# A change to a kernel

A Trainium2 kernel in raw Bass. Each change is traced through the code before it is run; then its result is given, and at the end why.

## The inputs

From the reference program:

~~~python
kernel_name = 'mk_gnn_resnorm_d4_gnn_r8_4e34e4'
~~~

The reference program's inputs, by name, type and shape:

~~~text
x: float32 [6250, 128]
src: int32 [106250]
dst: int32 [106250]
edge_type_2: int32 [106250]
edge_weight: float32 [106250]
L0_gnn_W1: float32 [128, 128]
L0_gnn_b1: float32 [128]
L0_gnn_W2: float32 [128, 128]
L0_gnn_b2: float32 [128]
L0_gnn_eps: float32 []
L0_gnn_gamma: float32 [128]
L0_gnn_beta: float32 [128]
L1_gnn_Wl0: float32 [128, 256]
L1_gnn_bl0: float32 [256]
L1_gnn_Wr0: float32 [128, 256]
L1_gnn_Wl1: float32 [256, 128]
L1_gnn_bl1: float32 [128]
L1_gnn_Wr1: float32 [256, 128]
L1_gnn_scale0: float32 []
L1_gnn_scale1: float32 []
L2_gnn_Wm: float32 [257, 128]
L2_gnn_bm: float32 [128]
L2_gnn_W1: float32 [256, 128]
L2_gnn_b1: float32 [128]
L2_gnn_W2: float32 [128, 128]
L2_gnn_b2: float32 [128]
L3_gnn_W_data: float32 [128, 128]
L3_gnn_b_data: float32 [128]
L3_gnn_W_control: float32 [128, 128]
L3_gnn_b_control: float32 [128]
L3_gnn_W_self: float32 [128, 128]
L3_gnn_b_self: float32 [128]
~~~

## The kernel

This version passes the check below. Parts that the changes do not touch are left out, as marked.

~~~python
from contextlib import ExitStack
import numpy as np
import concourse.bass as bass
from concourse import mybir
F32 = mybir.dt.float32
BF16 = mybir.dt.bfloat16
I32 = mybir.dt.int32
AX_X = mybir.AxisListType.X
ALU = mybir.AluOpType
ACT = mybir.ActivationFunctionType
P = 128
H = 128
H2 = 256
N = 6250
E = 106250
NT = -(-N // P)
NP = NT * P
N_ET = -(-E // P)
STEPS = N_ET + NT - 1
SC = -(-STEPS // P)
ROWS = SC * P
LAG = NT - 1
RING = 64
SLOT = 264
UP = 136
AHEAD = RING - LAG
GROUPS = (4,) * 11 + (3, 1, 1)
START = [sum(GROUPS[:g]) for g in range(len(GROUPS) + 1)]
NG = len(GROUPS)
GMAX = max(GROUPS)
OH_BATCH = 4
OH_RING = 3 * OH_BATCH
REGS = 8
# ... lines 34 to 39 left out
CH = 4
NCH = -(-N_ET // CH)
TURN, BACK = 2, 3
# ... lines 43 to 73 left out
REC_STEP, REC = 4, 64
WIN_EDGES = REC - REC_STEP + 1
PAIRS = NP // 4
SETS = 2 * -(-PAIRS // P)
# ... lines 78 to 93 left out
WSETS = SPANS + SETS
HALF_SETS = WSETS // 2
WINDOW_CHUNKS = ((0, HALF_SETS - SPANS), (HALF_SETS - SPANS, SETS))
# ... lines 97 to 102 stand in the diff
BATCH = 6
LEAD, REST = 4, 2
FIRST_STEPS = {"l3": SPAN + BATCH}
class Count:
    def __init__(self, sem):
        self.sem, self.n = sem, 0
    def up(self):
        self.n += 1
        return 1
# ... lines 112 to 131 left out
def region(buf, g, width, half=0):
    words = GMAX * H2 // (2 if g >= NG - 2 else 1)
    at0 = (words if g == NG - 1 else 0) + half * words // 2
# ... lines 135 to 164 left out
    order = [step for _, step in steps[:FIRST_STEPS.get(layer, 0)]]
# ... lines 166 to 171 left out
def dense_schedule(layer):
    stages, order = REGULAR[layer], product_order(layer)
    done = {j: n for n, (kind, j, q) in enumerate(order) if q == (SPAN if kind == "rows" else POS) - 1}
    late = [START[NG - 2], START[NG - 1]]
# ... lines 176 to 204 left out
def chunk_tiles(c):
    return range(c * CH, min((c + 1) * CH, N_ET))
class Plan:
    def __init__(self, k, layer, regular):
        self.k, self.layer, self.regular = k, layer, regular
# ... lines 210 to 217 left out
        self.before = LAYERS[:LAYERS.index(layer)]
# ... lines 219 to 224 left out
    def sem(self, stage):
        return self.k.sem(f"stage_{stage}")
# ... lines 227 to 237 left out
        if self.regular and layer in DENSE:
# ... lines 239 to 242 left out
    def landed(self, i):
        n = self.slots(self.layer)[0]
        slot = i % n
        earlier = sum(len(range(slot, self.slots(x)[1], self.slots(x)[0])) for x in self.before if slot < self.slots(x)[0])
        return self.k.gathered[slot], 16 * (earlier + i // n + 1)
# ... lines 248 to 265 left out
    T = k.nc.tensor
# ... lines 267 to 276 left out
def wait_landed(k, p, s):
    if s == 0 or p.newest(s) != p.newest(s - 1):
        k.nc.tensor.wait_ge(*p.landed(p.newest(s)))
def vector_one_hots(k, p, s, locs):
    V, n = k.nc.vector, min(OH_BATCH, STEPS - s)
# ... lines 282 to 285 left out
def vector_add(k, p, s, cols, n_banks):
    V = k.nc.vector
# ... lines 288 to 293 left out
    dst = k.ACC[:, bass.ds(V.snap(k.ve_regs[s % REGS], min_val=0, max_val=(NT - 1) * SLOT), cols)]
    V.tensor_tensor(dst, dst, place(s, k.bank[:n_banks], cols), ALU.add).then_inc(p.added, 1)
# ... lines 296 to 302 left out
def gpsimd_gathers(k, p, table, width, start):
    G = k.nc.gpsimd
    for i in range(start, N_ET):
        if i >= RING:
            G.wait_ge(p.product, p.last_step_of(i - RING) + 1)
        if i >= AHEAD:
            G.wait_ge(*p.landed(i - AHEAD))
        gather(k, p, i, table, width)
def gather(k, p, i, table, width, at=0):
    k.nc.gpsimd.indirect_dma_start(
        k.RG3[:, i % RING, at:at + width], None, table,
        bass.IndirectOffsetOnAxis(ap=k.SRC[:, i:i + 1], axis=0)).then_inc(p.landed(i)[0], 16)
def turn(k, g, src, width, banks, sem):
# ... lines 316 to 322 left out
def copy_out(k, g, dst, width, banks, sem):
    for b, lo in enumerate(range(0, GROUPS[g] * width, 512)):
# ... lines 325 to 327 left out
def copy_aux(k, g, banks, sem, dst=None):
    dst = k.AUX3[:, gslice(g), :] if dst is None else dst
# ... lines 330 to 344 left out
def vector_stats(k, p, g, src, stage):
    V, at0 = k.nc.vector, GMAX // 2 if g == NG - 1 else 0
    for q, j in enumerate(gtiles(g)):
        V.bn_stats(k.ST[:, at0 + q, :], src(j)).then_inc(k.order.sem, k.order.up())
# ... lines 349 to 356 left out
    V = k.nc.vector
# ... lines 358 to 365 left out
def scalar_squares(k, p, g, which, src, width, stage):
    A, n = k.nc.scalar, k.junk
    if k.squared:
        A.wait_ge(*k.squared)
    at0 = n.n
    for q, j in enumerate(gtiles(g)):
        if q >= 4:
            A.wait_ge(n.sem, at0 + q - 3)
# ... lines 374 to 386 left out
    V, o = k.nc.vector, k.order
# ... lines 388 to 393 left out
    V, o = k.nc.vector, k.order
# ... lines 395 to 404 left out
def store(k, p, what, g, dst, src, e=None):
# ... lines 406 to 408 left out
    e.dma_start(dst, src).then_inc(p.stored(what, g)[0], 16)
def tensor_l0(k, p):
    T = k.nc.tensor
    def node(stage, g):
# ... lines 413 to 417 left out
        elif stage == "first":
            T.wait_ge(*p.at("copy", g))
# ... lines 420 to 434 left out
    V, o = k.nc.vector, k.order
# ... lines 436 to 489 left out
    A = k.nc.scalar
# ... lines 491 to 529 left out
def tensor_l1a(k, p):
    T = k.nc.tensor
    def node(stage, g):
# ... lines 533 to 535 left out
        elif stage == "first":
            T.wait_ge(*p.at("copy", g))
# ... lines 538 to 557 left out
    V = k.nc.vector
# ... lines 559 to 609 left out
    A = k.nc.scalar
# ... lines 611 to 653 left out
    S = k.nc.sync
# ... lines 655 to 661 left out
def tensor_l1b(k, p):
    T = k.nc.tensor
    def node(stage, g):
# ... lines 665 to 667 left out
        elif stage == "first":
            T.wait_ge(*p.at("copy", g))
# ... lines 670 to 684 left out
    V = k.nc.vector
# ... lines 686 to 738 left out
    A = k.nc.scalar
# ... lines 740 to 774 left out
    S = k.nc.sync
# ... lines 776 to 785 left out
    rows = wide(region(k.HT, g, H2), H2)
    return ((rows[:, :, 0:H], k.ACCB3[:, gslice(g), 0:3 * H]),
            (rows[:, :, H:H2], wide(region(k.ZT, g, 3 * H // 2).bitcast(BF16), 3 * H)))
def store_messages(k, p, g, e):
    e.wait_ge(*p.at("lo", g))
    for n, (_, pieces) in enumerate(message_pieces(k, g)):
        store(k, p, ("l3", "l3b")[n], g, k.pieces["l3"].rearrange("(t p k) c -> k p t c", p=P, k=2)[n][:, gslice(g), :], pieces, e)
def tensor_l2(k, p):
    T = k.nc.tensor
    def node(stage, g):
# ... lines 796 to 798 left out
        elif stage == "first":
            T.wait_ge(*p.at("copy", g))
# ... lines 801 to 815 left out
    def newest_ready(s):
        if s == 0 or p.newest(s) // CH != p.newest(s - 1) // CH:
            T.wait_ge(k.sem("l2_back_copied"), p.newest(s) // CH + 1)
    def steps(which):
        for s in which:
            tensor_step(k, p, s, H + 1, 2, newest_ready)
# ... lines 822 to 832 stand in the diff
    for c in range(NCH):
        steps(k.slots[c][0])
        steps(k.slots[c][1])
# ... lines 836 to 841 left out
        for q in range(len(chunk_tiles(c))):
            t = T.transpose(k.bank[BACK][:, q * P:(q + 1) * P], k.SCAN[c % 2][:, q * P:(q + 1) * P], k.IDENT)
# ... lines 844 to 848 left out
def vector_l2(k, p):
    V, o = k.nc.vector, k.order
    def node(stage, g):
# ... lines 852 to 881 left out
        elif stage == "rest":
            V.wait_ge(*p.at("hi", g))
            for b, (rows, pieces) in enumerate(message_pieces(k, g)):
                t = V.tensor_tensor(rows, rows, pieces[:, :, 0:H], ALU.subtract)
            t.then_inc(p.sem(stage), 1)
        elif stage == "lo":
            V.wait_ge(*p.at("mid", g))
            for b, (rows, pieces) in enumerate(message_pieces(k, g)):
                t = V.tensor_tensor(pieces[:, :, 2 * H:3 * H], rows, pieces[:, :, H:2 * H], ALU.subtract)
            t.then_inc(p.sem(stage), 1)
    def steps(which):
        for s in which:
            vector_step(k, p, s, k.LOCEND, H + 1, 2)
# ... lines 895 to 901 stand in the diff
                                   ALU.add).then_inc(k.sem("l2_message"), 1)
    V.memset(k.ACC3[:, :, H:H + 1], 0.0).then_inc(k.sem("l2_acc_set"), 1)
    V.memset(k.RG3[:, :, H:H + 1], 1.0).then_inc(k.sem("l2_ones_set"), 1)
    for i in range(2 * CH):
        message(i)
    V.wait_ge(k.sem("l2_acc_set"), 1)
# ... lines 908 to 914 stand in the diff
            V.wait_ge(k.sem("l2_scanned"), c)
        V.tensor_tensor_scan(k.SCAN[c % 2][:, 0:n], k.MASK[:, c % 2, 0:n], k.bank[TURN][:, 0:n],
                             k.SCAN[(c - 1) % 2][:, 511:512] if c else -BIG, ALU.min,
                             ALU.max).then_inc(k.sem("l2_scanned"), 1)
        message((c + 2) * CH)
        steps(k.slots[c][0])
        message((c + 2) * CH + 1)
        steps(k.slots[c][1])
        message((c + 2) * CH + 2)
        steps(k.slots[c][2])
        message((c + 2) * CH + 3)
# ... lines 926 to 931 left out
def scalar_l2(k, p):
    A = k.nc.scalar
    def node(stage, g):
# ... lines 935 to 939 left out
        elif stage == "relu":
# ... lines 941 to 943 left out
            if before_group(g) >= 0 and p.regular:
                A.wait_ge(*p.at("lo", before_group(g)))
# ... lines 946 to 955 left out
        elif stage in ("hi", "mid"):
            A.wait_ge(*p.at("table" if stage == "hi" else "rest", g))
# ... lines 958 to 966 left out
    for c in range(NCH):
# ... lines 968 to 970 left out
        n, slot = len(chunk_tiles(c)), c * CH % RING
        A.wait_ge(k.sem("l2_back"), c + 1)
        if c * CH + CH > AHEAD:
            A.wait_ge(p.product, c * CH + CH - AHEAD)
        A.copy(k.RG3[:, slot:slot + n, 0:H], wide(k.bank[BACK][:, 0:n * P], P)).then_inc(k.sem("l2_back_copied"), 1)
        steps(k.slots[c][3])
    steps(k.slots[NCH][0])
    for stage, g in p.tail:
        node(stage, g)
        if stage == "lo":
            store_messages(k, p, g, A)
# ... lines 982 to 990 stand in the diff
    S = k.nc.sync
    def steps(which):
# ... lines 993 to 995 left out
    def node(stage, g):
        if stage == "table" and not p.regular:
            S.wait_ge(*p.at("table", g))
            store(k, p, "l3", g, table_rows(k.tab["l3"], g, 2), wide(region(k.HT, g, H2), H2))
        elif stage == "lo" and (stage, g) not in p.tail:
            store_messages(k, p, g, S)
    def load_mask(c):
        if c >= 2:
# ... lines 1004 to 1009 stand in the diff
        S.dma_start(k.SRCG[:], k.span3_dram).then_inc(k.sem("load_nodes"), 16)
    for c in range(NCH):
        if c + 2 < NCH:
            load_mask(c + 2)
        for which in k.slots[c]:
            steps(which)
    steps(k.slots[NCH][0])
    if not p.regular:
        for i in range(N_ET - AHEAD, N_ET):
            S.wait_ge(*p.landed(i))
# ... lines 1020 to 1035 left out
    T = k.nc.tensor
# ... lines 1037 to 1043 left out
    V = k.nc.vector
# ... lines 1045 to 1074 left out
    A = k.nc.scalar
# ... lines 1076 to 1090 left out
    S = k.nc.sync
# ... lines 1092 to 1107 left out
PIECE_CHUNKS = [(t, min(t + 4, NT)) for t in range(0, NT, 4)]
EARLY_PIECES = 7
def tensor_spans(k):
    T = k.nc.tensor
# ... lines 1112 to 1117 left out
    T, (first, last) = k.nc.tensor, TURNS[n]
# ... lines 1119 to 1127 left out
    V, o, n = k.nc.vector, k.order, len(MANY) * SPAN
# ... lines 1129 to 1143 left out
def vector_keys(k, n):
    V, o, (a, b) = k.nc.vector, k.order, WINDOW_CHUNKS[n]
    m = (b - a) * REC
    dst, src = k.RECW[n][:, :, 0:REC], k.RECW[n][:, :, REC:2 * REC]
# ... lines 1148 to 1154 left out
    V.tensor_scalar(low7, src, P - 1, None, ALU.bitwise_and).then_inc(k.sem("win_split"), 1)
# ... lines 1156 to 1158 left out
def scalar_cast(k, n):
    A, (a, b) = k.nc.scalar, WINDOW_CHUNKS[n]
    A.wait_ge(k.sem("win_split"), n + 1)
    A.copy(k.WTYP[:, a:b, :], wide(k.WTYPE[:, 0:(b - a) * REC], REC))
    A.copy(k.WSRC[:, a:b, :], wide(k.WLOW[:, 0:(b - a) * REC], REC)).then_inc(k.sem("win_cast"), 1)
def scalar_turned_table(k, n, which, bank):
    A, (first, last) = k.nc.scalar, TURNS[n]
    m, table = min(last * P, PAIRS) - first * P, (k.KT, k.ST16, k.KT1)[which]
    A.wait_ge(k.sem("win_turned"), 3 * n + which + 1)
    A.copy(table[:, first * P:first * P + m, :], bank[:, 0:m].unsqueeze(2).to_broadcast([P, m, 2])).then_inc(k.sem("win_copied"), 1)
def vector_piece(k, i):
    V, (a, b) = k.nc.vector, PIECE_CHUNKS[i]
    V.wait_ge(k.sem("x_hi"), i + 1)
    if i >= 3:
        V.wait_ge(k.sem("x_lo"), i - 2)
    V.tensor_tensor(k.R1[i % 3][:, 0:b - a, :], k.X[:, a:b, :], k.XP0[:, a:b, 0, :], ALU.subtract).then_inc(k.sem("x_rest"), 1)
def vector_last_piece(k, i):
    V, (a, b) = k.nc.vector, PIECE_CHUNKS[i]
    V.wait_ge(k.sem("x_mid"), i + 1)
    V.tensor_tensor(k.XP0[:, a:b, 2, :], k.R1[i % 3][:, 0:b - a, :], k.XP0[:, a:b, 1, :], ALU.subtract).then_inc(k.sem("x_lo"), 1)
# ... lines 1179 to 1184 left out
def scalar_middle_piece(k, i):
    A, (a, b) = k.nc.scalar, PIECE_CHUNKS[i]
    A.wait_ge(k.sem("x_rest"), i + 1)
    A.copy(k.XP0[:, a:b, 1, :], k.R1[i % 3][:, 0:b - a, :]).then_inc(k.sem("x_mid"), 1)
# ... lines 1189 to 1210 left out
    T, i = k.nc.tensor, p.from_matrix.index(j)
# ... lines 1212 to 1223 left out
        for n, (counts, rows) in enumerate(terms):
# ... lines 1225 to 1231 left out
def tensor_rows(k, p, j, t, own):
    T, i = k.nc.tensor, p.from_rows.index(j)
    s, width, bank = SPAN * i + t, H2 if p.layer == "l1b" else H, rows_bank(k, p, j)
# ... lines 1235 to 1248 left out
    T.wait_ge(*p.landed(s))
# ... lines 1250 to 1252 left out
    V, (i, t) = k.nc.vector, divmod(b * BATCH, SPAN)
# ... lines 1254 to 1266 left out
def gpsimd_rows(k, p, between=None):
    G, n = k.nc.gpsimd, SLOTS[p.layer]
    for i, j in enumerate(p.from_rows):
        for t in range(SPAN):
# ... lines 1271 to 1273 left out
            if s >= n:
                G.wait_ge(*p.stepped(s - n + 1))
            G.indirect_dma_start(k.rows[p.layer][s % n], None, k.pieces[p.layer],
                                 bass.IndirectOffsetOnAxis(ap=k.SRCG[:, at:at + 1], axis=0)).then_inc(p.landed(s)[0], 16)
# ... lines 1278 to 1289 left out
def store_pieces(k, p, g, table, pieces, what, e=None):
    (e or k.nc.sync).wait_ge(*p.at("lo", g))
    store(k, p, what, g, table_rows(table, g), pieces[:, gslice(g), :, :].rearrange("p t k c -> p t (k c)"), e)
def row_pieces_hi(k, p, g, dst, src, stage):
    k.nc.scalar.copy(dst, src).then_inc(p.sem(stage), 1)
def row_pieces_rest(k, p, g, dst, src, piece, stage):
    k.nc.vector.tensor_tensor(dst, src, piece, ALU.subtract).then_inc(p.sem(stage), 1)
def tensor_counts(k, i, u):
    T, unit, half = k.nc.tensor, UNITS * i + u, 2 * i + u // 4
# ... lines 1299 to 1308 left out
def dense_tensor_l0(k, p):
    T = k.nc.tensor
    def node(stage, g):
# ... lines 1312 to 1318 left out
        elif stage == "first":
            T.wait_ge(*p.at("copy", g))
# ... lines 1321 to 1340 left out
    for which in range(3):
# ... lines 1342 to 1345 left out
    T.wait_ge(k.sem("x_lo"), len(PIECE_CHUNKS))
# ... lines 1347 to 1366 left out
def dense_vector_l0(k, p):
    V, o = k.nc.vector, k.order
# ... lines 1369 to 1392 left out
    def places_out(late):
        V.wait_ge(k.sem("l0_places_turned"), 1 + late)
# ... lines 1395 to 1401 left out
    def sum_up(j):
        g, row = group_of(j), gbuf_row(k, 0, H)(j)
        V.wait_ge(*tile_done(p, j))
        if first_of_group(p, j) and g >= 2:
            V.wait_ge(*p.at("lo", buffer_before(g)))
            V.wait_ge(*p.at("mid", buffer_before(g)))
# ... lines 1408 to 1410 left out
    def node(stage, g):
# ... lines 1412 to 1451 left out
        elif stage == "rest":
            V.wait_ge(*p.at("hi", g))
            row_pieces_rest(k, p, g, aux, gbuf(k, g, 0, H), k.XB[:, gslice(g), 0, :], stage)
        elif stage == "lo":
            V.wait_ge(*p.at("mid", g))
# ... lines 1457 to 1493 left out
def dense_scalar_l0(k, p):
    A = k.nc.scalar
# ... lines 1496 to 1505 left out
    def node(stage, g):
# ... lines 1507 to 1509 left out
        elif stage == "relu":
            A.wait_ge(*p.at("first", g))
            if before_group(g) < 0:
                A.wait_ge(k.sem("park"), 16 * 3)
# ... lines 1514 to 1532 left out
        elif stage == "hi":
            A.wait_ge(*p.at("table", g))
            A.wait_ge(k.sem("store_x_pieces"), 16 * (len(PIECE_CHUNKS) + 2))
# ... lines 1536 to 1541 left out
    for i, (a, b) in enumerate(PIECE_CHUNKS):
        A.copy(k.XP0[:, a:b, 0, :], k.X[:, a:b, :]).then_inc(k.sem("x_hi"), 1)
# ... lines 1544 to 1549 left out
    for which in range(3):
# ... lines 1551 to 1553 left out
    A.wait_ge(k.sem("park"), 16 * 2)
# ... lines 1555 to 1569 left out
def dense_gpsimd_l0(k, p):
    G = k.nc.gpsimd
    def step_rows():
        G.wait_ge(*k.prepared("mask"))
# ... lines 1574 to 1578 left out
    G.wait_ge(k.sem("span_copied"), 1)
    G.wait_ge(k.sem("store_x_pieces"), 16 * len(PIECE_CHUNKS))
    gpsimd_rows(k, p, step_rows)
def dense_sync_l0(k, p):
    S = k.nc.sync
    S.wait_ge(*k.prepared("bases"))
    for n in range(2):
        S.dma_start(k.bases_dram[n].rearrange("(c p) -> c p", p=P), k.BROW2[:, n * P:(n + 1) * P]).then_inc(k.sem("park"), 16)
    S.wait_ge(k.sem("span_copied"), 2)
    S.dma_start(k.span3_dram, k.SPANT).then_inc(k.sem("load_spans"), 16)
    for i, (a, b) in enumerate(PIECE_CHUNKS):
        S.wait_ge(k.sem("x_lo"), i + 1)
        S.dma_start(k.pieces["l0"].rearrange("(t p) c -> p t c", p=P)[:, a:b, :],
                    k.XP0[:, a:b, :, :].rearrange("p t k c -> p t (k c)")).then_inc(k.sem("store_x_pieces"), 16)
    def prepared(n):
        if n == max(TURN_AT) + 2:
            S.wait_ge(k.sem("win_copied"), 3 * len(TURNS))
            S.dma_start(k.keys_dram[0], k.KT1.rearrange("p c d -> p (c d)")).then_inc(k.sem("store_x_pieces"), 16)
            S.dma_start(k.keys_dram[1], k.ST16.rearrange("p c d -> p (c d)")).then_inc(k.sem("store_x_pieces"), 16)
        if n == PLACES_AT + 8:
            S.wait_ge(k.sem("l0_places_copied"), 2)
            S.dma_start(k.loc_dram, k.LATER_NXT).then_inc(k.sem("park"), 16)
# ... lines 1601 to 1620 left out
def dense_tensor_l1a(k, p):
    T = k.nc.tensor
    def node(stage, g):
# ... lines 1624 to 1632 left out
        elif stage == "first":
            T.wait_ge(*p.at("copy", g))
# ... lines 1635 to 1644 left out
    for n, (kind, j, q) in enumerate(p.order):
# ... lines 1646 to 1648 left out
            tensor_sums(k, p, j, q, lambda i, s: [(slab(k, "l1a", i), k.XB[:, s, :, :].rearrange("p k c -> p (k c)"))])
        for stage, g in p.due.get(n, ()):
            node(stage, g)
    for stage, g in p.tail:
        node(stage, g)
def dense_vector_l1a(k, p):
    V = k.nc.vector
    def sum_up(j):
        g = group_of(j)
        V.wait_ge(*tile_done(p, j))
        if first_of_group(p, j) and g >= 2:
            V.wait_ge(*p.at("lo", buffer_before(g)))
        V.tensor_reduce(gbuf_row(k, 0, H)(j), sums_of(k, p, j), AX_X, ALU.add).then_inc(p.summed, 1)
    def node(stage, g):
# ... lines 1663 to 1696 left out
        elif stage == "rest":
            V.wait_ge(*p.at("hi", g))
# ... lines 1699 to 1706 left out
                                    wide(k.bank[low(g)[b]][:, 0:n * H], H), spread(k.bl1, n, H), ALU.add)
            t.then_inc(p.sem(stage), 1)
# ... lines 1709 to 1717 stand in the diff
        for stage, g in p.due.get(n, ()):
            node(stage, g)
    for stage, g in p.tail:
        node(stage, g)
def dense_scalar_l1a(k, p):
    A = k.nc.scalar
    def node(stage, g):
# ... lines 1725 to 1755 left out
        elif stage == "hi":
# ... lines 1757 to 1759 left out
            A.wait_ge(*p.at("hturn", g))
            copy_out(k, g, k.ZT, H2, banks_of(g), p.sem(stage))
# ... lines 1762 to 1768 stand in the diff
        node(stage, g)
        if stage == "lo":
# ... lines 1771 to 1774 left out
def dense_sync_l1a(k, p):
    S, ahead = k.nc.sync, len(k.slabs["l1a"])
    def node(stage, g):
# ... lines 1778 to 1780 left out
        elif stage == "lo":
            store_pieces(k, p, g, k.pieces["l1b"], k.XP1, "pieces1")
    def reload(i, h):
        if i + ahead < len(COUNTED):
# ... lines 1785 to 1791 stand in the diff
        if kind == "matrix" and q == 0 and j != COUNTED[0]:
            reload(COUNTED.index(j) - 1, 1)
# ... lines 1794 to 1800 left out
    for stage, g in p.tail:
        if stage != "lo":
            node(stage, g)
def tensor_typed_counts(k, i, u):
    T, unit, quarter = k.nc.tensor, UNITS * i + u, 4 * i + u // 2
# ... lines 1806 to 1816 left out
def dense_tensor_l1b(k, p):
    T = k.nc.tensor
    def node(stage, g):
# ... lines 1820 to 1824 left out
        elif stage == "first":
            T.wait_ge(*p.at("copy", g))
# ... lines 1827 to 1849 left out
    V = k.nc.vector
# ... lines 1851 to 1855 left out
        bank = rows_bank(k, p, j) if j in p.from_rows else k.bank[p.from_matrix.index(j) % N_SUMS]
# ... lines 1857 to 1910 left out
        for n, (dst, values, numbers) in enumerate(((k.TKEY, KEYS, k.IOTAB1), (k.TSRC, P, k.IOTAB))):
# ... lines 1912 to 1937 left out
    A = k.nc.scalar
# ... lines 1939 to 1983 left out
def dense_sync_l1b(k, p):
    S, ahead = k.nc.sync, len(k.slabs["l1b"])
# ... lines 1986 to 1990 left out
    def load_nodes(g):
        S.wait_ge(*p.stored("nodes", g))
        S.dma_start(k.ACC3[:, gslice(g), 0:H], k.nodes_dram[:, gslice(g), 0:H]).then_inc(k.sem("load_nodes"), 16)
        S.dma_start(k.AUX3[:, gslice(g), :], k.nodes_dram[:, gslice(g), H:H2]).then_inc(k.sem("load_nodes"), 16)
# ... lines 1995 to 2030 left out
    early = [g for stage, g in sum(p.due.values(), []) if stage == "table"]
    S.wait_ge(p.product, 2 * len(p.from_matrix))
# ... lines 2033 to 2039 stand in the diff
    for g in early:
# ... lines 2041 to 2047 stand in the diff
            load_nodes(g)
def load_messages(k, p, g):
    S = k.nc.sync
    S.wait_ge(*p.stored("l3", g))
    S.wait_ge(*p.stored("l3b", g))
    S.dma_start(k.YP[:, gslice(g), :], k.pieces["l3"].rearrange("(t p k) c -> p t (k c)", p=P, k=2)[:, gslice(g), :]).then_inc(
        k.sem("park"), 16)
def load_typed_slab(k, p, i, h):
    if i < len(TYPED):
        a, b = ((0, HALF), (HALF, NT))[h]
        for buf, dram in ((k.slabs["l3"], k.counts_dram[TYPED[i]]), (k.slabs1, k.typed_dram[i])):
            k.nc.sync.dma_start(buf[i % 2][:, a:b, :].rearrange("p s d -> p (s d)"),
                                dram[:, a * P:b * P]).then_inc(slab_landed(k, p, i, h)[0], 16)
# ... lines 2061 to 2064 left out
def dense_tensor_l3(k, p):
    T = k.nc.tensor
    def node(stage, g):
# ... lines 2068 to 2071 left out
        elif stage == "first":
            T.wait_ge(*p.at("copy", g))
            products(k, g, lambda q: blocks(k.ZT, g, q), [k.wst[:]], H, high(g), p.sem(stage))
    for n, (kind, j, q) in enumerate(p.order):
        if kind == "rows":
# ... lines 2077 to 2083 stand in the diff
            node(stage, g)
    for stage, g in p.tail:
        node(stage, g)
def dense_vector_l3(k, p):
    V, o = k.nc.vector, k.order
    def first_type(i, h):
# ... lines 2090 to 2094 left out
        t = V.tensor_tensor(both, both, k.slabs1[i % 2][:, a:b, :], ALU.subtract)
# ... lines 2096 to 2139 left out
def dense_scalar_l3(k, p):
    A = k.nc.scalar
    def node(stage, g):
        if stage == "copy":
# ... lines 2144 to 2151 left out
    for n in range(len(p.order)):
        for stage, g in p.due.get(n, ()):
            node(stage, g)
# ... lines 2155 to 2161 stand in the diff
    def output(g):
        S.wait_ge(*p.at("normalise", g))
        full = min(START[g + 1], N // P)
# ... lines 2165 to 2192 left out
def prep_gpsimd(k, a):
    G = k.nc.gpsimd
    G.wait_ge(k.load_dst.sem, k.load_dst.n)
    G.tensor_copy(k.IDB, k.IDENT)
    G.tensor_copy(k.IOTAB, k.IOTA)
    G.tensor_scalar(k.IOTAB1, k.IOTA, float(P), None, ALU.add).then_inc(k.sem("prep_numbers"), 1)
    G.wait_ge(*k.prepared("tile_index"))
    G.indirect_dma_start(k.BROWS, None, a["dst_rows"],
                         bass.IndirectOffsetOnAxis(ap=k.TKI, axis=0)).then_inc(k.sem("gather_boundary_rows"), 16)
    G.wait_ge(k.sem("win_starts"), 1)
# ... lines 2203 to 2205 left out
    for n, (first, last) in enumerate(WINDOW_CHUNKS):
        G.wait_ge(k.sem("win_starts"), n + 1)
# ... lines 2208 to 2211 left out
def prep_tensor(k, a):
    T = k.nc.tensor
# ... lines 2214 to 2239 left out
    T.transpose(k.bank[7][0:SC, 3 * P:4 * P], k.SLF[:, SC:2 * SC], k.IDENT).then_inc(k.prepared("slots_turned")[0], 1)
def prep_vector(k, a):
    V, o, col, TK, BK = k.nc.vector, k.prep_order, k.col, k.TK, k.BK
# ... lines 2243 to 2252 left out
        rows = k.PS[:, 0:HALF_SETS // 3, 0:3 * (P + 1)].rearrange("p b (s e) -> p b s e", e=P + 1)
# ... lines 2254 to 2285 left out
    V.tensor_tensor(k.APART, k.ZT[:, 0:ROWS].bitcast(I32), k.HT[:, 0:ROWS].bitcast(I32), ALU.subtract).then_inc(o.sem, o.up())
# ... lines 2287 to 2299 left out
    V.tensor_scalar(col(2600, P), k.BROWF, k.BOUND, None, ALU.is_lt, ALU.add, accum_out=k.CNT).then_inc(o.sem, o.up())
# ... lines 2301 to 2330 left out
    V.tensor_tensor(DIFF, ROWF[:, 0:NT], ROWF[:, P:P + NT], ALU.subtract).then_inc(o.sem, o.up())
# ... lines 2332 to 2335 left out
    V.tensor_tensor(DIFF, DIFF, NSTEP, ALU.subtract).then_inc(o.sem, o.up())
# ... lines 2337 to 2343 left out
        V.tensor_tensor_reduce(out=col(4800 + 64 * c, NT), in0=GE, in1=DIFF, scale=1.0, scalar=0.0, op0=ALU.mult,
                               op1=ALU.add, accum_out=ISUM[:, c:c + 1]).then_inc(o.sem, o.up())
# ... lines 2346 to 2364 left out
    V.tensor_scalar(k.APART, k.APART, 2.0, None, ALU.is_lt, ALU.add, accum_out=k.BAD[:, 2:3])
# ... lines 2366 to 2374 left out
    V.tensor_scalar(SLI, k.ISI, RING - 1, None, ALU.bitwise_and).then_inc(o.sem, o.up())
# ... lines 2376 to 2385 left out
def prep_sync(k, a):
    S = k.nc.sync
    def load(count, dst, src):
        S.dma_start(dst, src).then_inc(count.sem, 16)
# ... lines 2390 to 2396 left out
    rows = lambda v: v.rearrange("p (c e) -> p c e", e=P)
# ... lines 2398 to 2424 left out
def places_gpsimd(k):
    G = k.nc.gpsimd
    G.wait_ge(*k.prepared("bases"))
    for c in range(SC):
        for rows, src in ((k.DCUR, k.dst_table), (k.DNXT, k.next_rows)):
# ... lines 2430 to 2433 left out
    T = k.nc.tensor
# ... lines 2435 to 2441 left out
def places_vector(k):
    V, o = k.nc.vector, k.order
# ... lines 2444 to 2457 left out
    for n, dst in enumerate((k.LOC, k.LOCEND)):
        for h in range(2):
            c0, c1 = (0, 4) if h == 0 else (4, SC)
            V.wait_ge(k.sem("prep_places_turned"), 2 * n + h + 1)
            V.tensor_copy(dst[:, c0 * P:c1 * P], k.bank[2 * n + h][:, 0:(c1 - c0) * P]).then_inc(k.sem("prep_tables"), 1)
def places_sync(k):
    S = k.nc.sync
    S.wait_ge(*k.prepared("bases"))
    for dst, src in ((k.SRC, k.src_cols), (k.TYPE, k.type_cols), (k.WEIGHT, k.weight_cols), *k.late_weights):
        S.dma_start(dst, src).then_inc(k.load_src.sem, 16)
# ... lines 2468 to 2473 left out
SRC_A, SRC_B, SLAB = NT * 384, 4 * NT * 64, NT * 64
PARK = SRC_A + SRC_B + 2 * 4 * H2
# ... lines 2476 to 2485 left out
def build(nc, a, out):
    ctx = ExitStack()
    with ctx:
# ... lines 2489 to 2491 left out
        def sem(name):
            if name not in named:
                named[name] = scope[-1].enter_context(nc.semaphore(name))
            return named[name]
# ... lines 2496 to 2501 left out
        def dram(name, shape, dt=F32):
            return nc.dram_tensor(name, shape, dt, kind="Internal").ap()
        k.sem = sem
        k.prepared = prepared
        k.X = sb("x_nodes", [P, NT, H])
        k.ARENA = sb("arena", [P, ARENA])
        k.RING = sb("ring_of_rows", [P, RING_WORDS])
        k.SRC, k.WEIGHT = k.RING[:, 0:N_ET].bitcast(I32), k.RING[:, N_ET:2 * N_ET]
        k.SCAN = [k.RING[:, 2 * N_ET + n * 512:2 * N_ET + (n + 1) * 512] for n in range(2)]
        k.SRCG, k.DLG = sb("span_sources", [P, len(MANY) * SPAN], I32), sb("span_targets", [P, len(MANY) * SPAN, 2], BF16)
        k.CST = sb("consts", [P, 3 * P + 3 * SC + 1 + NT + 2 * WSETS])
# ... lines 2513 to 2532 left out
        park = at(PARK, 2 * ROWS + ROWS + 512)
# ... lines 2534 to 2536 left out
        sa = at(0, SRC_A)
# ... lines 2538 to 2549 left out
        k.rows = {"l0": rows_at(k.RING, 192), "l1a": rows_at(k.RING, 192), "l1b": rows_at(sb_[:, 2 * SLAB:2 * SLAB + 14 * 384], 384),
                  "l3": rows_at(k.RING, 192)}
# ... lines 2552 to 2583 left out
        scratch = sb_[:, 4 * SETS * 32:]
# ... lines 2585 to 2591 left out
        k.IDENT, k.SHIFT2, k.IOTA = k.CST[:, 0:P], k.CST[:, 0:2 * P], k.CST[:, 2 * P:3 * P]
# ... lines 2593 to 2598 left out
        k.ACC3, k.RG3 = wide(k.ACC[:, :], SLOT), wide(k.RG[:, :], SLOT)
# ... lines 2600 to 2602 left out
        k.bank = [k.PS[:, b, :] for b in range(8)]
# ... lines 2604 to 2615 left out
        k.wms, k.bm = sb("l2_wm", [P, 2, H]), sb("l2_bm", [P, H])
# ... lines 2617 to 2620 left out
        k.ww, k.wst = gap[1][:, 5 * H:6 * H], gap[1][:, 6 * H:7 * H]
        k.late_weights = (
            (k.ww, a["l2_wm"][2 * H:2 * H + 1, :].to_broadcast([P, H])),
            (k.w1_2, a["l2_w1"].rearrange("(k p) h -> p k h", p=P)), (k.w2_2, a["l2_w2"]),
# ... lines 2625 to 2630 stand in the diff
        k.mask_dram = dram("scan_mask", [1, ROWS * P], BF16)
        k.src3_dram = dram("src_type_cols", [P, N_ET], I32)
        k.aux1 = dram("h1_wr1", [NP, H])
        k.counts_dram = dram("edge_counts", [NT, P, NT * P], BF16)
        k.pieces = {"l0": dram("x_pieces", [NP, 3 * H], BF16), "l1a": dram("l1_pieces", [NP, 3 * H], BF16),
                    "l1b": dram("h1_pieces", [NP, 3 * H2], BF16), "l3": dram("message_pieces", [2 * NP, 3 * H], BF16)}
        k.keys_dram = dram("typed_keys", [2, P, 2 * PAIRS], BF16)
        k.span3_dram = dram("span_messages", [P, len(MANY) * SPAN], I32)
        k.typed_dram = dram("typed_counts", [len(TYPED), P, NT * P], BF16)
        k.nodes_dram = dram("l2_nodes", [P, NT, H2])
        k.loc_dram, k.bases_dram = dram("places", [P, ROWS]), dram("step_bases", [2, ROWS], I32)
        k.dst_table, k.records = a["dst_rows"], a["records"]
        k.gathered = [sem(f"gathered{n}") for n in range(AHEAD)]
# ... lines 2644 to 2651 left out
        k.DPREV, k.AHEAD, k.APART = marks[:, 0:ROWS].bitcast(I32), marks[:, ROWS:2 * ROWS].bitcast(I32), marks[:, 2 * ROWS:3 * ROWS]
# ... lines 2653 to 2670 left out
        def program(regular):
            k.order, k.junk, k.squared = Count(k.prep_order.sem), Count(sem("scalar_squared")), None
            k.order.n = k.prep_order.n
            k.slots = l2_slots(regular)
            plan = None
            if not regular:
# ... lines 2677 to 2680 left out
            for layer in LAYERS:
                before, plan = plan, Plan(k, layer, regular)
                programs = (DENSE_PROGRAMS if plan.dense else LAYER_PROGRAMS)[layer]
                for e, write in zip((nc.tensor, nc.vector, nc.scalar, nc.gpsimd, nc.sync), programs):
# ... lines 2685 to 2691 stand in the diff
                        after_layer(k, e, before)
# ... lines 2693 to 2700 stand in the diff
        def branch(regular):
            common = set(named)
            with ExitStack() as own:
                scope.append(own)
                program(regular)
# ... lines 2706 to 2712 left out
def kernel(**k):
    import concourse.bacc as bacc
    from concourse.bass_utils import run_bass_kernel_spmd as run
    def padded(v, n, fill):
        v = np.asarray(v)
        return np.concatenate([v, np.full((n - v.shape[0],) + v.shape[1:], fill, v.dtype)])
    src, dst = np.asarray(k["src"]), np.asarray(k["dst"])
    tiles = lambda v: padded(v, N_ET * P, 0).reshape(N_ET, P).T
    edge_rows = lambda v: padded(v, ROWS * P, NO_NODE).reshape(ROWS, P)
    consts = np.zeros((P, 3 * P + 3 * SC + 1 + NT + 2 * WSETS), np.float32)
# ... lines 2723 to 2738 left out
    rows_of = lambda v, fill: np.lib.stride_tricks.sliding_window_view(padded(v, E + ahead + REC, fill), REC)[:E + ahead:REC_STEP]
    source_and_type = np.stack([src, np.asarray(k["edge_type_2"])], axis=1).astype(np.int16).view(np.int32)[:, 0]
    records = np.concatenate([rows_of(dst, NO_NODE), rows_of(source_and_type, 0)], axis=1).astype(np.int32)
    next_half = REC // REC_STEP
    r = lambda name: np.asarray(k[name]).reshape(1, -1)
    arrays = {
        "x": padded(k["x"], NP, 0), "src_cols": tiles(src), "type_cols": tiles(k["edge_type_2"]),
        "dst_rows": edge_rows(dst), "next_rows": edge_rows(dst[1:]),
        "prev_rows": edge_rows(np.concatenate([np.full(1, NO_NODE, dst.dtype), dst])),
        "row_before": edge_rows(np.concatenate([np.zeros(P, dst.dtype), dst])),
# ... lines 2749 to 2755 stand in the diff
        "l1_wl0": k["L1_gnn_Wl0"], "l1_wr0": k["L1_gnn_Wr0"], "l1_wl1": k["L1_gnn_Wl1"], "l1_wr1": k["L1_gnn_Wr1"],
        "l1_bl0": r("L1_gnn_bl0"), "l1_bl1": r("L1_gnn_bl1"),
        "l2_wm": k["L2_gnn_Wm"], "l2_bm": r("L2_gnn_bm"), "l2_w1": k["L2_gnn_W1"], "l2_b1": r("L2_gnn_b1"),
# ... lines 2759 to 2768 left out
~~~

## The check

Each version is built for the chip and then run in the instruction-level simulator with its race detector on. The run must end, and the outputs must be finite and agree with the reference within bounds. A version can fail by a data race, a semaphore race, a deadlock, NaN or inf, wrong values, a read of memory that it has not written, or a refusal by the build. The simulator fills memory that was never written with NaN and refuses most reads of bytes that still belong to an earlier tile.

## Change 1, to the kernel above

~~~diff
--- before.py
+++ after.py
@@ -97,6 +97,8 @@
 TURNS = [(a, min(a + 4, SETS // 2)) for a in range(0, SETS // 2, 4)]
 TURN_AT = {4 + 2 * n: (1 + n // 3, n % 3) for n in range(3 * (len(TURNS) - 1))}
 PLACES_AT = 30
+WEIGHTS_AT = 12
+PARKED = 3 + 2 + 1 + 2
 PREPARED = ("compared", "tile_index", "bounds", "step_tile", "bad", "flag", "slots", "mask", "bases")
 PREPARED_BY_TENSOR = ("counted", "spread", "bad_summed", "slots_turned")
 SLOTS = {"l0": 14, "l1a": 14, "l1b": 14, "l3": 14}
@@ -822,11 +824,21 @@
             if s in p.due:
                 node(*p.due[s])
     def turn_messages(c):
-        T.wait_ge(k.sem("l2_message"), chunk_tiles(c)[-1] + 1)
+        tiles = chunk_tiles(c)
+        if not p.regular:
+            T.wait_ge(k.sem("l2_message"), tiles[-1] + 1)
         if c:
             T.wait_ge(k.sem("l2_scanned"), c)
-        for q, i in enumerate(chunk_tiles(c)):
-            t = T.transpose(k.bank[TURN][:, q * P:(q + 1) * P], k.RG3[:, i % RING, UP:UP + H], k.IDENT)
+        if p.regular:
+            T.wait_ge(k.sem(f"load_mask_{c % 2}"), 32 * (c // 2 + 1))
+            T.matmul(k.bank[TURN][:, 0:len(tiles) * P], k.WW9, k.W9[c % 2][:, 0:len(tiles) * P], start=True, stop=False)
+        for q, i in enumerate(tiles):
+            rows, turned = k.RG3[:, i % RING, UP:UP + H], k.bank[TURN][:, q * P:(q + 1) * P]
+            if p.regular:
+                T.wait_ge(*p.landed(i))
+                t = T.matmul(turned, rows, k.IDENT, start=False, stop=i == tiles[-1])
+            else:
+                t = T.transpose(turned, rows, k.IDENT)
         t.then_inc(k.sem("l2_turned"), 1)
     turn_messages(0)
     T.wait_ge(k.sem("l2_acc_set"), 1)
@@ -895,7 +907,7 @@
             if s in p.due:
                 node(*p.due[s])
     def message(i):
-        if i < N_ET:
+        if i < N_ET and not p.regular:
             V.wait_ge(*p.landed(i))
             rows = k.RG3[:, i % RING, UP:UP + H]
             V.scalar_tensor_tensor(rows, k.ww[:], k.WEIGHT[:, i:i + 1], rows, ALU.mult,
@@ -908,7 +920,7 @@
     for c in range(NCH):
         n = len(chunk_tiles(c)) * P
         V.wait_ge(k.sem("l2_turned"), c + 1)
-        V.wait_ge(k.sem(f"load_mask_{c % 2}"), 16 * (c // 2 + 1))
+        V.wait_ge(k.sem(f"load_mask_{c % 2}"), (32 if p.regular else 16) * (c // 2 + 1))
         if c >= 2:
             V.wait_ge(k.sem("l2_back"), c - 1)
         if c:
@@ -982,9 +994,11 @@
 def gpsimd_l2(k, p):
     G = k.nc.gpsimd
     for i in range(N_ET):
-        if i >= AHEAD:
+        if i >= AHEAD and p.regular and i % CH == 0:
+            G.wait_ge(k.sem("l2_turned"), (i - AHEAD) // CH + 1)
+        if i >= AHEAD and not p.regular:
             G.wait_ge(k.sem("l2_message"), i - AHEAD + 1)
-        if i >= RING and i % CH == 0:
+        if i >= RING and i % CH == 0 and not p.regular:
             G.wait_ge(k.sem("l2_turned"), (i - RING) // CH + 1)
         gather(k, p, i, k.tab["l2"], H, UP)
 def sync_l2(k, p):
@@ -1004,6 +1018,9 @@
             S.wait_ge(k.sem("l2_scanned"), c - 1)
         S.dma_start(k.MASK[:, c % 2, :], k.mask_dram[0:1, c * 512:(c + 1) * 512].to_broadcast([P, 512])).then_inc(
             k.sem(f"load_mask_{c % 2}"), 16)
+        if p.regular:
+            m = len(chunk_tiles(c)) * P
+            S.dma_start(k.W9[c % 2][:, 0:m], k.weight_parts_dram[:, c * CH * P:c * CH * P + m]).then_inc(k.sem(f"load_mask_{c % 2}"), 16)
     load_mask(0)
     load_mask(1)
     if p.regular:
@@ -1709,9 +1726,19 @@
         elif stage == "lo":
             V.wait_ge(*p.at("mid", g))
             row_pieces_rest(k, p, g, k.XP1[:, gslice(g), 1, :], gbuf(k, g, 0, H2), k.XP1[:, gslice(g), 0, :], stage)
+    def weight_parts(late):
+        V.wait_ge(k.sem("x_mid" if late else "x_hi"), len(PIECE_CHUNKS) + 1)
+        for whole, (hi, mid, lo) in ((k.EW, k.EW_PARTS), (k.EWW, k.EWW_PARTS)):
+            if late:
+                t = V.tensor_tensor(lo, whole, mid, ALU.subtract)
+            else:
+                t = V.tensor_tensor(whole, whole, hi, ALU.subtract)
+        t.then_inc(k.sem("x_lo" if late else "x_rest"), 1)
     vector_rows_hot(k, p, 0)
     vector_rows_hot(k, p, 1)
     for n in range(len(p.order)):
+        if n in (WEIGHTS_AT + 4, WEIGHTS_AT + 12):
+            weight_parts(n > WEIGHTS_AT + 4)
         for done in p.sum_at.get(n, ()):
             sum_up(done)
         vector_after_step(k, p, n)
@@ -1762,7 +1789,17 @@
         elif stage == "mid":
             A.wait_ge(*p.at("rest", g))
             row_pieces_hi(k, p, g, k.XP1[:, gslice(g), 0, :], gbuf(k, g, 0, H2), stage)
+    def weight_parts(late):
+        if late:
+            A.wait_ge(k.sem("x_rest"), len(PIECE_CHUNKS) + 1)
+        else:
+            A.wait_ge(k.sem("park"), 16 * (3 + 2))
+        for whole, (hi, mid, lo) in ((k.EW, k.EW_PARTS), (k.EWW, k.EWW_PARTS)):
+            t = A.copy(mid if late else hi, whole)
+        t.then_inc(k.sem("x_mid" if late else "x_hi"), 1)
     for n in range(len(p.order)):
+        if n in (WEIGHTS_AT, WEIGHTS_AT + 8):
+            weight_parts(n > WEIGHTS_AT)
         for stage, g in p.due.get(n, ()):
             node(stage, g)
     for stage, g in p.tail:
@@ -1785,7 +1822,18 @@
             S.wait_ge(p.product, 2 * i + h + 1)
             S.wait_ge(*slab_stored(k, i + ahead))
             load_slab(k, p, i + ahead, h)
+    def store_weights():
+        S.wait_ge(k.sem("x_lo"), len(PIECE_CHUNKS) + 1)
+        for n in range(3):
+            for m in range(3):
+                S.dma_start(k.weight_parts_dram[3 * n + m:3 * n + m + 1, :].rearrange("o (p e) -> (o p) e", p=P),
+                            k.EW_PARTS[n]).then_inc(k.sem("store_x_pieces"), 16)
+            S.dma_start(k.row_parts_dram[n:n + 1, :], k.EWW_PARTS[n]).then_inc(k.sem("store_x_pieces"), 16)
+    S.dma_start(k.EW, k.weights).then_inc(k.sem("park"), 16)
+    S.dma_start(k.EWW, k.weights_row).then_inc(k.sem("park"), 16)
     for n in range(len(p.order) + STORE_LAG):
+        if n == WEIGHTS_AT + 16:
+            store_weights()
         kind, j, q = p.order[n] if n < len(p.order) else ("", 0, 0)
         if kind == "matrix" and q == HALF // POS:
             reload(COUNTED.index(j), 0)
@@ -2033,7 +2081,6 @@
     S.wait_ge(*p.stepped(SPAN * len(p.from_rows)))
     S.wait_ge(k.sem("l1b_counted"), UNITS * len(TYPED))
     S.dma_start(k.SRC, k.src_cols).then_inc(k.sem("park"), 16)
-    S.dma_start(k.WEIGHT, k.weight_cols).then_inc(k.sem("park"), 16)
     S.wait_ge(k.sem("store_typed"), 16 * len(TYPED))
     for dst, src in ((k.LOCEND, k.loc_dram), (k.BASES, k.bases_dram)):
         S.dma_start(dst, src).then_inc(k.sem("park"), 16)
@@ -2041,7 +2088,8 @@
         load_nodes(g)
     for g in (NG - 4, NG - 3):
         S.wait_ge(*p.stored("nodes", g))
-    for dst, src in k.late_weights:
+    S.wait_ge(k.sem("store_x_pieces"), 16 * (len(PIECE_CHUNKS) + 2 + 12))
+    for dst, src in k.regular_weights:
         S.dma_start(dst, src).then_inc(k.sem("load_nodes"), 16)
     for g in range(NG):
         if g not in early:
@@ -2077,7 +2125,7 @@
             tensor_rows(k, p, j, q, None)
         else:
             if j == TYPED[0] and q == 0:
-                T.wait_ge(k.sem("park"), 16 * (3 + 2 + 2 + NG))
+                T.wait_ge(k.sem("park"), 16 * (PARKED + NG))
             tensor_sums(k, p, j, q, lambda i, s: [(k.slabs["l3"][i % 2], k.YP[:, s, 0:3 * H]),
                                                   (k.slabs1[i % 2], k.YP[:, s, 3 * H:6 * H])])
         for stage, g in p.due.get(n, ()):
@@ -2155,7 +2203,7 @@
     for stage, g in p.tail:
         node(stage, g)
 def dense_gpsimd_l3(k, p):
-    k.nc.gpsimd.wait_ge(k.sem("load_nodes"), 32 * NG + 16 * len(k.late_weights) + 16)
+    k.nc.gpsimd.wait_ge(k.sem("load_nodes"), 32 * NG + 16 * len(k.regular_weights) + 16)
     gpsimd_rows(k, p)
 def dense_sync_l3(k, p):
     S = k.nc.sync
@@ -2625,6 +2673,17 @@
             (k.b2_2, a["l2_b2"].to_broadcast([P, H])), (k.wst, a["l3_wst"]), (k.wdc[:, 0, :], a["l3_wdt"]),
             (k.wdc[:, 1, :], a["l3_wct"]), (k.bdc[:, 0:H], a["l3_bd"].to_broadcast([P, H])),
             (k.bdc[:, H:H2], a["l3_bc"].to_broadcast([P, H])), (k.bs, a["l3_bs"].to_broadcast([P, H])))
+        split = lambda v, at0, n: [v[:, at0 + m * ((n + 1) // 2):at0 + (m + 1) * ((n + 1) // 2)].bitcast(BF16)[:, 0:n] for m in range(3)]
+        scratch = sa[:, NT * 192 + 2 * SLAB:]
+        k.weights, k.weights_row = a["weights"], a["l2_wm"][2 * H:2 * H + 1, :]
+        k.EW, k.EW_PARTS = scratch[:, 0:N_ET], split(scratch, N_ET, N_ET)
+        rows = scratch[0:1, N_ET + 3 * ((N_ET + 1) // 2):]
+        k.EWW = rows[:, 0:H]
+        k.EWW_PARTS = [*split(rows, H, H)[0:2], scratch[0:1, 0:H // 2].bitcast(BF16)]
+        k.weight_parts_dram, k.row_parts_dram = dram("weight_parts", [9, N_ET * P], BF16), dram("weight_row_parts", [3, H], BF16)
+        k.WW9 = k.ww[0:9, 0:H // 2].bitcast(BF16)
+        k.W9 = [k.RING[0:9, N_ET + n * 256:N_ET + (n + 1) * 256].bitcast(BF16) for n in range(2)]
+        k.regular_weights = (*((k.WW9[3 * n:3 * n + 3, :], k.row_parts_dram) for n in range(3)), *k.late_weights[1:])
         k.src_cols, k.type_cols, k.weight_cols, k.next_rows = a["src_cols"], a["type_cols"], a["weight_cols"], a["next_rows"]
         k.tab = {"l0": a["x"], "l1a": dram("tab_l1a", [NP, H]), "l1b": dram("tab_l1b", [NP, H2]),
                  "l2": dram("tab_l2", [NP, H]), "l3": dram("tab_l3", [2 * NP, H])}
@@ -2685,7 +2744,7 @@
                     if layer == "l2" and regular and e is nc.gpsimd:
                         for g in (NG - 2, NG - 1):
                             e.wait_ge(*before.stored("l2", g))
-                        e.wait_ge(sem("park"), 16 * (3 + 2 + 2))
+                        e.wait_ge(sem("park"), 16 * PARKED)
                         write(k, plan)
                         continue
                     if before:
@@ -2693,8 +2752,8 @@
                     elif not regular:
                         after_preparation(k, e)
                     if layer == "l2" and regular:
-                        e.wait_ge(sem("load_nodes"), 32 * NG + 16 * len(k.late_weights))
-                        e.wait_ge(sem("park"), 16 * (3 + 2 + 2))
+                        e.wait_ge(sem("load_nodes"), 32 * NG + 16 * len(k.regular_weights))
+                        e.wait_ge(sem("park"), 16 * PARKED)
                     if layer == "l3" and not regular:
                         e.wait_ge(sem("load_src3"), 16)
                     write(k, plan)
@@ -2749,7 +2808,8 @@
         "ahead_rows": padded(dst[WIN_EDGES:], ROWS * P, 2 * NO_NODE).reshape(ROWS, P),
         "records": np.concatenate([records[:-next_half], records[next_half:]], axis=1),
         "thresholds": window.T.reshape(1, -1).astype(np.int16),
-        "weight_cols": tiles(k["edge_weight"]), "consts": consts,
+        "weight_cols": tiles(k["edge_weight"]),
+        "weights": padded(k["edge_weight"], N_ET * P, 0).reshape(P, N_ET), "consts": consts,
         "l0_w1t": k["L0_gnn_W1"].T, "l0_w2t": k["L0_gnn_W2"].T, "l0_b1": r("L0_gnn_b1"), "l0_b2": r("L0_gnn_b2"),
         "l0_gamma": r("L0_gnn_gamma"), "l0_beta": r("L0_gnn_beta"), "l0_eps": r("L0_gnn_eps"),
         "l1_scale0": r("L1_gnn_scale0"), "l1_scale1": r("L1_gnn_scale1"),
~~~

### Trace

1. The hunks in order.
 - Constants `WEIGHTS_AT = 12` and `PARKED = 8`.
 - `turn_messages`: for `p.regular`, a K=9 matmul of `WW9` by `W9[c % 2]` into bank `TURN`, then four matmuls by `IDENT` that accumulate.
 - `message` is off when regular.
 - The vector mask wait becomes 32 per use.
 - `gpsimd_l2` waits on `l2_turned` in place of `l2_message`.
 - `load_mask` gains a second DMA into `W9`.
 - l1a vector, scalar and sync: splitting `EW`/`EWW` into bf16 parts and 12 stores on `store_x_pieces`.
 - l1b sync: the `WEIGHT` load goes, a `store_x_pieces` wait comes, and `regular_weights` is loaded.
 - l3 tensor and gpsimd, and the program waits: new counts.
 - New views and DRAM tensors in `build`, and the host array `weights`.

2. Sizes: N_ET = 831, NCH = 208 (last chunk 3 tiles), NT = 49, AHEAD = 16, RING = 64, and 13 piece chunks.

3. Algebra. `T.matmul(bank, WW9, W9)` gives [H, n*P] with entry sum over k of WW9[k,h]*W9[k,e]. DRAM row 3n+m holds weight part n, and `WW9[3*n:3*n+3]` holds the three parts of the weight row, so all nine cross products appear. Then `T.matmul(turned, rows, k.IDENT)` adds rows[e,h] at [h,e]. That is the old message, turned.
 Edge order: `weights` is reshaped (P, N_ET), stored with `(p e)`, so the DRAM row is flat edge order. Chunk c reads c*512 onward; tile i, row e is edge i*128+e, as in `tiles(src)`. The last chunk reads 105984 to 106368, exactly N_ET*P. The values agree.

4. Does accumulation use proper bits? The Trainium skill's PSUM page says a start clears the bank's bits over the written quadrants and sets those of its columns. The first matmul writes M=128 and 512 columns (384 in the last chunk), all columns that the later ones add to. No other group opens in that bank meanwhile: `BACK` is bank 3. Outputs are fp32 and 512 wide, one bank. Could a NaN row spread through the identity sum? All 128 rows are gathered with padded src 0 from finite table rows, and each tile is awaited by `T.wait_ge(*p.landed(i))`. Closed.

5. Gather pacing. At i=16 gpsimd waits for `l2_turned` >= 1, so tiles 0..3 have landed and been read; gathers 16..19 reuse the sems of 0..3. At i=64 it waits for 13, so tiles up to 51 are turned and slot 0 is long free. At i=828 it waits for 204, tiles up to 815. Sem `gathered[i % 16]` cannot take the increments of i before tensor's wait for i-16 has passed. Turn c needs gathers of 4c..4c+3, which need `l2_turned` c-3: no cycle.

6. `load_mask_{c%2}`: two DMAs of 16 each per use. Load c waits for `l2_scanned` c-1, meaning scan c-2 is done, and that scan followed turn c-2 through `l2_turned`. So tensor and vector both passed 32*((c-2)//2+1) before new increments, and both `W9[c%2]` and the mask are free. The waits ask for the full total, as the DMA page requires of shared semaphores. Tensor's turn c needs load c, whose own wait is only for scan c-2. No cycle.

7. `W9` bytes: RING words 831..1343, bf16 512 wide each. `SRC` is 0..831 and `SCAN` begins at 1662. The former `WEIGHT` words are free since its regular load and read are both gone. Base partition 0 for both `W9` and `WW9`, K=9 each. `ww` rows 0..8 are filled by three DMAs, awaited by `load_nodes` at 32*NG+16*len(regular_weights).

8. `park`: l0 puts 3 (two bases, one loc), l1a 2, l1b `SRC` 1 and LOCEND/BASES 2: total 8 = `PARKED`; `load_messages` in l2 adds NG. Can l0's wait for 16*3 be met by the l1a loads? Scalar does that wait at the first `relu`; sync leaves l0 only behind stages that follow that group, so it has passed. The wait of 16*5 follows all five increments, and the sixth comes in l1b after `p.stepped`. Closed.

9. `store_x_pieces`: 13+2 in l0, then 9+3 = 12 in l1a, total 27, equal to the l1b wait. l0's waits of 13 and 15 are passed before l1a. The l1b wait precedes the load of row parts, and the same sync queue later reads `weight_parts_dram`, so both DRAM reads are ordered.

10. l1a chain. Scalar n=12: waits for park 80, hi copies, `x_hi` 14. Vector n=16: rest, `x_rest` 14. Scalar n=20: mid, `x_mid` 14. Vector n=24: lo, `x_lo` 14. Sync n=28: stores. In l0 each semaphore reached 13. Each wait points at an earlier point of another engine's list, and the park DMAs stand before sync's loop, so no cycle. Slabs for tensor steps up to 24 were asked for by sync before n=28.

11. Scratch. sa is 18816 words and scratch starts at 9408+6272 = 15680, leaving 3136. EW 831, parts 3*416 reach 2079; EWW and two parts reach 2335. It fits. `EWW_PARTS[2]` is `scratch[0:1, 0:H // 2]`, on top of EW row 0. Is EW still wanted? Its last readers are scalar's mid copy, awaited through `x_mid`, and the vector subtraction that makes EW's lo, issued just before the overwrite. This is a write after read on one engine; the Trainium skill's VectorE page says the next op does not start until the pipe empties, and its warning concerns read after write. The stores read the parts, not EW. The overlap is harmless.

12. Who else owns those scratch words? The layouts of l0, l1a and l1b (the lines near 2538) and `after_layer` are left out, so neither the reuse in l1b before the 12 stores finish nor earlier use can be settled from the print. The name `scratch` is rebound in `build`; a later use of the older one is also not printed.

13. Legality: fp32 minus bf16 to bf16 is the form of `vector_last_piece`; bf16 and fp32 matmuls each have both operands of one dtype. The DMAs into `WW9` are bf16 to bf16 and write partitions 3 and 6, which a DMA may do. The non-regular path keeps its transpose, its 16s and its `l2_message` waits.

14. Weighing: counts, ring reuse, bits and edge order all close. The riskiest access is the scratch region of step 11; within the printed lines it closes by `V.wait_ge(k.sem("x_mid" if late else "x_hi"), len(PIECE_CHUNKS) + 1)` and, for DRAM, by the wait for 27 stores. What remains is an unseen overlap, which would show as a data race. The forecast is a pass.

Verdict before the run: it passes the check (chance of passing: 69 in 100).

### Result

The version failed with a data race.

~~~text
RaceCondition: Single-core race (core 0)
WRITE(arena) without proper synchronization with prior op READ(arena) which is DVE instruction #944, but this WRITE is only synchronized with DVE instructions through #943.
Prior Instruction I-12991 : DVE TensorTensor wait:S[x_mid]>=14 out=[dt.bfloat16@arena_set+34686:[[73216, 128], [1, 831]]] in=[dt.float32@arena_set+15680:[[36608, 128], [1, 831]], dt.bfloat16@arena_set+33854:[[73216, 128], [1, 831]]] op=AluOpType.subtract 
Current Instruction I-12992 : DVE TensorTensor out=[dt.bfloat16@arena_set+31360:[[73216, 1], [1, 128]]] in=[dt.float32@arena_set+17759:[[36608, 1], [1, 128]], dt.bfloat16@arena_set+35902:[[73216, 1], [1, 128]]] op=AluOpType.subtract  update:S[x_lo]++1
~~~

## Trying a fix

The message names two VectorE subtractions in `weight_parts(True)`. #944 reads float32 `EW` from word 15680 and writes its low part. The next writes bfloat16 from element 31360, which is word 15680: `EWW_PARTS[2]`, set by the change to `scratch[0:1, 0:H // 2]`, lies on `EW` row 0. Its wait reaches only #943. Step 11 saw this overlap and cleared it by issue order, but queue order alone does not prove the earlier read finished. The first subtraction signals nothing. A repair must make it complete before the overwrite starts, or separate the words. An increment and wait on `k.order`, VectorE's own count, does the former and claims no word whose owner is likely set in left-out lines. The early pass and ScalarE's copies do not overlap this way.

~~~diff
--- before.py
+++ after.py
@@ -1731,5 +1731,9 @@
         for whole, (hi, mid, lo) in ((k.EW, k.EW_PARTS), (k.EWW, k.EWW_PARTS)):
             if late:
+                if whole is k.EWW:
+                    V.wait_ge(k.order.sem, k.order.n)
                 t = V.tensor_tensor(lo, whole, mid, ALU.subtract)
+                if whole is k.EW:
+                    t.then_inc(k.order.sem, k.order.up())
             else:
                 t = V.tensor_tensor(whole, whole, hi, ALU.subtract)
~~~

The increment sits on the subtraction that reads `EW`, and the wait stands before the one that overwrites it, so the reported pair is ordered. `k.order` rises by one when emitted, so later waits count it. The wait looks back on its own queue and closes no cycle. The `x_lo` count stays 14. What remains is a second race in the left-out arena layout or in `l2`, hidden until now. A pass is more likely than not. Chance of passing: 77 in 100.

The patched version passed the check.

The pass confirms that an increment on the `EW` subtraction and a wait before the `EWW` one cure the race; the patched version was not run on a chip. Nothing of the change is undone; only the back-to-back issue of those two subtractions is given up. One wording is false: "Its wait reaches only #943". The second subtraction shows no wait; the message says what its write is synchronized with.

## Why change 1 failed

The rule comes from the message: issue order on one Vector queue does not order a write after a read for the checker, so a wait that covers the reader's completion, or an explicit drain, must stand between the two. Before the change neither subtraction existed, and the regular path loaded the weights whole into `WEIGHT`, so this pair of accesses was not there to order.

Chip harm is not settled. The VectorE page says that a next op that is not held starts earlier, and the stale data that it measured between two ops came from reads after writes. The overwritten words hold the first 64 of the 831 elements read in partition 0, so harm is unlikely; this is inferred, not measured.

The trace in hindsight. Step 11 found the exact pair and the exact bytes, then closed them with "the next op does not start until the pipe empties, and its warning concerns read after write" and "The overlap is harmless." The same page qualifies that sentence: a next op that is not held starts earlier. All operands of both ops start at partition 0, so by that model the second is not held. The step turned a warning about read after write into permission for write after read, and did not ask whether the race detector accepts queue order.

The printed code showed the gap: in the late branch only the final `t.then_inc` exists, and no wait stands between the two subtractions. Elsewhere the kernel counts single Vector instructions, as in `V.bn_stats(k.ST[:, at0 + q, :], src(j)).then_inc(k.order.sem, k.order.up())`, the same count that the patched version uses. Step 14 repeated the error: the `x_mid` wait it named as closing the overlap orders ScalarE's copy before the pair, not the pair itself. The figures of steps 2, 8 and 9 hold: 831 tiles, 208 chunks, `PARKED` 8 and 27 stores.

To carry over. When a change lays one compute output over another buffer to save space, list that buffer's last compute reader on the same engine too, and either keep the words apart or order the write after that read's completion, by an explicit drain or by an increment and a wait that may also run through another engine; "not a read after write" does not close the pair for this race detector.
